# A change to a kernel

A Trainium2 kernel in raw Bass. Each change is traced through the code before it is run; then its result is given, and at the end why.

## The inputs

The reference program's inputs, by name, type and shape:

~~~text
x: float32 [3125, 64]
src: int32 [100000]
dst: int32 [100000]
edge_attr_2: float32 [100000, 2]
L0_gnn_W1: float32 [64, 64]
L0_gnn_a_src1: float32 [64]
L0_gnn_a_dst1: float32 [64]
L0_gnn_b1: float32 [64]
L0_gnn_W2: float32 [64, 64]
L0_gnn_a_src2: float32 [64]
L0_gnn_a_dst2: float32 [64]
L0_gnn_b2: float32 [64]
L1_gnn_W_fc: float32 [64, 64]
L1_gnn_W_attn: float32 [1, 386]
L1_gnn_W_edge: float32 [2, 2]
L1_gnn_W_e2n: float32 [64, 2]
L1_gnn_W_m1: float32 [64, 64]
L1_gnn_W_m2: float32 [64, 64]
L2_gnn_Wk: float32 [2, 64, 64]
L2_gnn_bk: float32 [2, 64]
L2_gnn_Wq: float32 [2, 64, 64]
L2_gnn_bq: float32 [2, 64]
L2_gnn_Wv: float32 [2, 64, 64]
L2_gnn_bv: float32 [2, 64]
L2_gnn_Ws: float32 [2, 64, 64]
L2_gnn_bs: float32 [2, 64]
L2_gnn_bias: float32 [2, 64]
L2_gnn_gamma: float32 [2, 64]
L2_gnn_beta: float32 [2, 64]
L3_gnn_W1: float32 [64, 128]
L3_gnn_b1: float32 [64]
L3_gnn_W2: float32 [64, 64]
L3_gnn_b2: float32 [64]
~~~

## The kernel

This version passes the check below. Parts that the changes do not touch are left out, as marked.

~~~python
import concourse.bass as bass
from concourse import mybir
from contextlib import ExitStack
f32 = mybir.dt.float32
i32 = mybir.dt.int32
u32 = mybir.dt.uint32
bf16 = mybir.dt.bfloat16
ALU = mybir.AluOpType
ACT = mybir.ActivationFunctionType
AX = mybir.AxisListType
P = 128
N, E, D = 3125, 100000, 64
TILES = -(-N // P)
# ... lines 14 to 16 left out
Q = 4
SPANS = -(-CHUNKS // Q)
U = 4
NG = -(-(SPANS + TILES - 1) // U) * U
VB = -(-NG * Q // P)
# ... lines 22 to 29 stand in the diff
BIG = 1e30
LN_EPS = 1e-5
BN_EPS = 1e-5
class At:
    def __init__(self, c, i=None):
        self.c, self.i = c, i
    def times(self, m, a=0):
        return self.c * m + a if self.i is None else self.i * (m * U) + (self.c * m + a)
    def rounds(self, m, a=0):
        return (self.c // U) * m + a if self.i is None else self.i * m + ((self.c // U) * m + a)
    @property
    def slot(self):
        return self.c % U
    def par(self, n):
        return self.c % n
def steps(e, stages):
    top = max(lag for lag, _ in stages)
    first = -(-(top + U) // U) * U
    def one(c, i=None):
        for lag, fn in stages:
            if i is not None or 0 <= c - lag < NG:
                fn(At(c - lag, i))
    for s in range(first):
        one(s)
    with e.Fori(0, (NG - first) // U) as i:
        for k in range(U):
            one(first + k, i)
    for s in range(NG, NG + top):
        one(s)
def build(nc, A, out):
    ctx = ExitStack()
    with ctx, nc.allow_non_contiguous_dma(reason="small columns and transposed weights"):
        def sb(name, shape, dt=f32):
            return ctx.enter_context(nc.sbuf_tensor(name, shape, dt))
# ... lines 64 to 66 left out
        def sem(name):
            if name not in made:
                made[name] = ctx.enter_context(nc.semaphore(name))
            return made[name]
# ... lines 71 to 82 left out
        def gate(e, who, s, val):
            if isinstance(val, int):
                if val > 0:
                    e.wait_ge(s, val)
            else:
                e.wait_ge(s, val)
                e.sem_inc(sem("passed_" + who), 1)
        def hold(e, s, val):
# ... lines 91 to 97 stand in the diff
        X1 = sb("X1", [P, TILES, D])
        TB = sb("TB", [P, TILES, 128])
# ... lines 100 to 106 stand in the diff
        XT = sb("XT", [D + 1, TILES * P])
        WAUG = [sb(f"WAUG{k}", [D + 1, w]) for k, w in enumerate([WT + 2] * 3 + [4 * D] * 2 + [2 * D])]
        WIN = sb("WIN", [D, 8, D])
        WTT = sb("WTT", [D, 6, D])
        W2T = sb("W2T", [D, D])
        AV = sb("AV", [D, 10])
# ... lines 113 to 121 left out
        CONST = sb("CONST", [P, 1])
        BN = sb("BN", [P, 4, D])
        ident = sb("ident", [P, P])
# ... lines 125 to 130 stand in the diff
        FLD = sb("FLD", [P, NF, VP])
        TVR = sb("TVR", [1, VP], i32)
        AS = sb("AS", [P, TILES])
        ATB = sb("ATB", [P, 3, TILES], bf16)
        zeros = sb("zeros", [P, P])
        RSTV = sb("RSTV", [P, VB, P])
        ENDV = sb("ENDV", [P, VB, P])
        PM = sb("PM", [P, VB, P])
        SMK = sb("SMK", [P, VB, P])
        HASR = sb("HASR", [1, VP])
        HASE = sb("HASE", [1, VP])
        CINS = sb("CINS", [P, 2, VB])
        CNT = sb("CNT", [P, 2, TILES])
        prep = ExitStack()
        def tmp(name, shape, dt=f32):
            return prep.enter_context(nc.sbuf_tensor(name, shape, dt))
        ioi = tmp("ioi", [P, P], i32)
        iop = tmp("iop", [P, 1], i32)
# ... lines 149 to 152 left out
        START = tmp("START", [P, 32])
        VT_F = tmp("VT_F", [P, 32])
        VT_I = tmp("VT_I", [P, 32], i32)
        VIO_I = tmp("VIO_I", [P, VB], i32)
        VIO = tmp("VIO", [P, VB])
        CMP = tmp("CMP", [P, VB, TILES - 1])
        TVP = tmp("TVP", [P, VB])
# ... lines 160 to 180 stand in the diff
        MSG = sb("MSG", [P, 2, Q, D])
        XS = MSG
        HT = sb("HT", [D, 2, Q * P])
        B = [pb(f"bank{k}", [P, 512]) for k in range(7)]
        BT = pb("bankT", [P, 1024], bf16)
        block = ctx.enter_context(nc.Block())
        AP_ATT = ["L0a", "L0b", "L1"]
        x_t = A["x"]
        def tiled(ap):
            return ap.rearrange("(t p) w -> p t w", p=P)
        KINDS = ["A", "A", "A", "B", "B", "C"]
        NA_BEFORE = [0, 1, 2, 3, 3, 3]
        ROUNDS = NG // U
        def grp(n, g, per=1, a=0):
# ... lines 195 to 206 stand in the diff
            def gather(g):
                gate(e, "pool", sem("idx_ready"), grp(n, g))
                for q in range(Q):
                    e.indirect_dma_start(
                        out=G[:, g.slot, q, 0:w], out_offset=None, in_=tabs[n][:, :],
                        in_offset=bass.IndirectOffsetOnAxis(ap=IDX[:, g.slot, q:q + 1], axis=0),
# ... lines 213 to 227 stand in the diff
            e.wait_ge(sem("parts_ready"), n + 1)
# ... lines 229 to 259 stand in the diff
        LASTR = XT[0:1, 0:VP]
        CARRY = XT[0:1, VP:2 * VP + 1]
        HALVES = [(0, 4), (4, VB)]
        def turn_blocks(e, src, b0, name):
            for h, (k0, k1) in enumerate(HALVES):
                for k in range(k0, k1):
                    mm = e.transpose(B[b0 + h][:, (k - k0) * P:(k - k0 + 1) * P], src(k), ident[:, :])
            mm.then_inc(sem(name), 1)
        def row_out(e, src, name):
            for h, (k0, k1) in enumerate(HALVES):
                for k in range(k0, k1):
                    mm = e.transpose(B[4 + h][0:1, (k - k0) * P:(k - k0 + 1) * P], src(k), ident[:, :])
            mm.then_inc(sem(name), 1)
        def row_in(e, src, name):
            for k in range(VB):
                mm = e.transpose(B[6][:, k:k + 1], src(k), ident[0:1, 0:1])
            mm.then_inc(sem(name), 1)
# ... lines 277 to 291 left out
        def act_segments(e, n):
            e.wait_ge(sem("scores_turned"), n + 1)
            for h, (k0, k1) in enumerate(HALVES):
                mm = e.activation(SV[:, k0:k1, :].rearrange("p k i -> p (k i)"), B[2 + h][:, 0:(k1 - k0) * P], ACT.Copy)
            mm.then_inc(sem("scores_in_rows"), 1)
# ... lines 297 to 299 left out
            for h, (k0, k1) in enumerate(HALVES):
                e.activation(FLD[:, F_M, k0 * P:k1 * P], B[h][:, 0:(k1 - k0) * P], ACT.Copy)
            e.wait_ge(sem("weights_back"), n + 1)
            for h, (k0, k1) in enumerate(HALVES):
                mm = e.activation(FLD[:, F_W, k0 * P:k1 * P], B[2 + h][:, 0:(k1 - k0) * P], ACT.Copy)
            mm.then_inc(sem("attention_ready"), 1)
# ... lines 306 to 312 stand in the diff
            e.wait_ge(sem("scores_in_rows"), n + 1)
            for k in range(VB):
                sc = e.tensor_tensor_scan(FV[:, k, :], RSTV[:, k, :], SV[:, k, :], -BIG, ALU.add, ALU.max)
            sc.then_inc(sem("prefix_done"), 1)
            e.wait_ge(sem("prefix_row"), n + 1)
            e.memset(CARRY[:, 0:1], -BIG)
            e.tensor_copy(LASTR[:, 0:4 * P], B[4][0:1, :])
            v(e.tensor_copy(LASTR[:, 4 * P:VP], B[5][0:1, 0:VP - 4 * P]))
            e.tensor_tensor_scan(CARRY[:, 1:VP + 1], HASR[:, :], LASTR, -BIG, ALU.add, ALU.max).then_inc(sem("prefix_carry"), 1)
            e.wait_ge(sem("prefix_cols"), n + 1)
            v(e.tensor_copy(CINS[:, 0, :], B[6][:, 0:VB]))
            v(e.tensor_tensor(MV, PM[:, :, :], CINS[:, 0, :].unsqueeze(2).to_broadcast([P, VB, P]), ALU.add))
            v(e.tensor_tensor(FV, MV, FV, ALU.max))
            for k in range(VB):
                sc = e.tensor_tensor_scan(MV[:, k, ::-1], ENDV[:, k, ::-1], FV[:, k, ::-1], -BIG, ALU.add, ALU.max)
            sc.then_inc(sem("suffix_done"), 1)
            e.wait_ge(sem("suffix_row"), n + 1)
            e.memset(CARRY[:, VP:VP + 1], -BIG)
            e.tensor_copy(LASTR[:, 0:4 * P], B[4][0:1, :])
            v(e.tensor_copy(LASTR[:, 4 * P:VP], B[5][0:1, 0:VP - 4 * P]))
            e.tensor_tensor_scan(XT[0:1, 2 * VP - 1:VP - 1:-1], HASE[:, ::-1], XT[0:1, VP - 1::-1], -BIG, ALU.add, ALU.max)\
                .then_inc(sem("suffix_carry"), 1)
            e.wait_ge(sem("suffix_cols"), n + 1)
            v(e.tensor_copy(CINS[:, 1, :], B[6][:, 0:VB]))
            v(e.tensor_tensor(FV, SMK[:, :, :], CINS[:, 1, :].unsqueeze(2).to_broadcast([P, VB, P]), ALU.add))
            v(e.tensor_tensor(MV, MV, FV, ALU.max))
            e.sem_inc(sem("maxima_done"), 1)
            v(e.tensor_tensor(FV, SV, MV, ALU.subtract))
            e.sem_inc(sem("exponents_done"), 1)
            e.wait_ge(sem("attention_ready"), n + 1)
# ... lines 343 to 362 stand in the diff
                mm.then_inc(sem("picked"), 1)
            return fn
# ... lines 365 to 371 stand in the diff
                steps(e, [(0, pe_spread(e, n, B[0])),
                          (1, pe_pick(e, n, D, lambda g, q: MSG[:, g.par(2), q, :], ("msg_ready", GATP[n])))])
# ... lines 374 to 386 stand in the diff
                    gate(e, "pe", sem("scanned"), grp(0, g, a=-1))
                    e.matmul(B[1][0:D, :], W2T[:, :], HT[:, g.par(2), :], start=True, stop=True).then_inc(sem("mlp_on_pe"), 1)
                def back(g):
                    gate(e, "pe", sem("scanned"), grp(0, g))
                    gate(e, "pe", sem("ends_copied"), grp(0, g, a=-1))
# ... lines 392 to 406 stand in the diff
            if kind == "A":
                steps(e, [(0, act_indices(e, n))])
            elif kind == "B":
                def gates(g):
                    gate(e, "act", sem("pre_ready"), grp(PREP[n], g))
                    gate(e, "act", sem("msg_ready"), grp(GATP[n], g, a=-2))
                    e.activation(SG[:, g.par(2), :, :], PR[:, g.par(2), :, :], ACT.Sigmoid).then_inc(sem("gate_ready"), 1)
                steps(e, [(0, act_indices(e, n)), (3, gates)])
            else:
                def hidden(g):
                    gate(e, "act", sem("pre_ready"), grp(2, g))
                    gate(e, "act", sem("hT_on_pe"), grp(0, g, a=-2))
                    e.activation(SG[:, g.par(2), :, :], PR[:, g.par(2), :, :], ACT.Relu).then_inc(sem("hidden_ready"), 1)
# ... lines 420 to 434 stand in the diff
                gate(e, "dve", sem("picked"), grp(n, g))
                hold(e, sem("sums_added"), grp(n, g, a=-1))
                e.tensor_tensor(ACC[:, bass.ds(t, 1), 0:w], ACC[:, bass.ds(t, 1), 0:w],
                                B[5 + g.par(2)][:, 0:w].unsqueeze(1), ALU.add).then_inc(sem("sums_added"), 1)
            return fn
        def one_hots(e, g, field, weight=None):
            for q in range(Q):
                vq = bass.ds(g.times(Q, q), 1)
                oh = e.tensor_scalar(OEF[:, g.par(2), q * P:(q + 1) * P], iotab[:, :], FLD[:, field, vq],
                                     None if weight is None else FLD[:, weight, vq], ALU.is_equal,
                                     *([] if weight is None else [ALU.mult]))
            oh.then_inc(sem("ohF_ready"), 1)
        def dve_pass(e, n):
            kind = KINDS[n]
            if kind == "A":
                def weigh(g):
                    gate(e, "dve", sem("picked"), grp(n, g, a=-2))
                    one_hots(e, g, F_DREL, F_W)
                def join(g):
# ... lines 454 to 460 stand in the diff
                if kind == "B":
                    gate(e, "dve", sem("gate_ready"), grp(GATP[n], g, a=-2))
                else:
                    gate(e, "dve", sem("hidden_ready"), grp(0, g, a=-2))
                hold(e, sem("spread_on_pe"), grp(PREP[n], g))
                e.tensor_tensor(PR[:, g.par(2), :, :], B[0][:, 0:Q * D].rearrange("p (q d) -> p q d", q=Q),
                                G[:, g.slot, :, 0:D], ALU.add).then_inc(sem("pre_ready"), 1)
            if kind == "B":
                def msg(g):
                    gate(e, "dve", sem("picked"), grp(n, g, a=-2))
                    one_hots(e, g, F_DREL)
# ... lines 472 to 483 stand in the diff
                        init = -BIG
# ... lines 485 to 537 stand in the diff
            x_in = sem("x_in")
            e.dma_start(DST_I, dst.rearrange("(p i) -> p i", p=125)).then_inc(sem("dst_in"), 16)
            e.wait_ge(sem("cleared"), 1)
            e.dma_start(X[:, 0:TILES - 1, :], x_t[0:(TILES - 1) * P, :].rearrange("(t p) w -> p t w", p=P)).then_inc(x_in, 16)
            e.dma_start(X[0:LASTN, TILES - 1, :], x_t[(TILES - 1) * P:N, :]).then_inc(x_in, 16)
            w_in = sem("weights_in")
            n = [0]
            def load(o, i):
                e.dma_start(o, i).then_inc(w_in, 16)
                n[0] += 16
            for c, nm in enumerate(["L0_gnn_W1", "L0_gnn_W2", "L1_gnn_W_fc", "L1_gnn_W_m1", "L1_gnn_W_m2"]):
                load(WIN[:, c, :], A[nm])
            load(WIN[:, 5:7, :].rearrange("o c d -> o (c d)"), A["L3_gnn_W1"])
            load(WIN[:, 7, :], A["L3_gnn_W2"])
            for c, nm in enumerate(["L0_gnn_a_src1", "L0_gnn_a_dst1", "L0_gnn_a_src2", "L0_gnn_a_dst2"]):
                load(AV[:, c:c + 1], A[nm].unsqueeze(1))
# ... lines 554 to 571 left out
        def act_prep(e):
            src, dst, attr = A["src"], A["dst"], A["edge_attr_2"]
# ... lines 574 to 605 left out
            e.dma_start(TVR[:, :].rearrange("o (k p) -> o k p", p=P), tv_d[:, :].unsqueeze(0)).then_inc(sem("walk_in"), 16)
        RECORD_PUTS = 20
        def pool_prep(e):
# ... lines 609 to 614 left out
            e.iota(VIO_I[:, :], [[P, VB]], base=0, channel_multiplier=1).then_inc(sem("iota_done"), 1)
            e.wait_ge(sem("record_in"), 16 * RECORD_PUTS)
            e.wait_ge(sem("walk_done"), 1)
            for k in range(VB):
                e.indirect_dma_start(out=REC_S[:, k, :], out_offset=None, in_=rec_d[:, :],
                                     in_offset=bass.IndirectOffsetOnAxis(ap=CVI[:, k:k + 1], axis=0)).then_inc(sem("records_in"), 16)
        def dve_prep(e, v):
            v(e.memset(X[:, TILES - 1, :], 0.0))
# ... lines 623 to 629 stand in the diff
                e.memset(WAUG[k][D:D + 1, 0:D], 0.0)
            e.memset(WAUG[5][D:D + 1, 0:D], 0.0)
            e.memset(START[:, 0:32], 0.0).then_inc(sem("cleared"), 1)
# ... lines 633 to 636 left out
            e.tensor_copy(iotab[:, :], ioi[:, :])
            e.tensor_copy(iotaf[:, :], ioi[:, :])
            e.tensor_copy(VIO[:, :], VIO_I[:, :])
            v(e.tensor_copy(iopf[:, :], iop[:, :]))
            e.tensor_scalar(identb[:, :], iotab[:, :], iopf[:, :], None, ALU.is_equal)
            v(e.tensor_scalar(ident[:, :], iotaf[:, :], iopf[:, :], None, ALU.is_equal))
            v(e.tensor_scalar(lastones[:, :], ones[:, :], iopf[:, :], float(LASTN), ALU.mult, ALU.mult))
            v(e.tensor_scalar(lastones[:, :], lastones[:, :], float(LASTN * LASTN), None, ALU.is_lt))
            e.sem_inc(sem("constants_done"), 1)
# ... lines 646 to 650 left out
            e.sem_inc(sem("starts_counted"), 1)
# ... lines 652 to 654 left out
            v(e.tensor_scalar(VT_F[:, :], VT_F[:, :], float(SPANS - 1), None, ALU.min))
            v(e.tensor_tensor(VT_F[:, :], VT_F[:, :], iotaf[:, 0:32], ALU.add))
            v(e.tensor_scalar(VT_F[:, :], VT_F[:, :], float(Q), None, ALU.mult))
            v(e.tensor_tensor(CMP[:, :, :], VIO[:, :].unsqueeze(2).to_broadcast([P, VB, TILES - 1]),
                              VT_F[:, 1:TILES].unsqueeze(1).to_broadcast([P, VB, TILES - 1]), ALU.is_ge))
            v(e.tensor_reduce(TVP[:, :], CMP[:, :, :], AX.X, ALU.add))
            v(e.scalar_tensor_tensor(out=CVF[:, :], in0=TVP[:, :], scalar=-float(Q), in1=VIO[:, :], op0=ALU.mult, op1=ALU.add))
            v(e.tensor_scalar(CVF[:, :], CVF[:, :], float(CHUNKS), None, ALU.min))
            e.tensor_copy(TVPI[:, :], TVP[:, :])
            v(e.tensor_copy(CVI[:, :], CVF[:, :]))
            e.sem_inc(sem("walk_done"), 1)
            e.wait_ge(sem("records_in"), 16 * VB)
            f = lambda k: VF[:, k, :, :]
            rec = lambda k: REC_S[:, :, k * P:(k + 1) * P]
            tv = TVP[:, :].unsqueeze(2).to_broadcast([P, VB, P])
# ... lines 670 to 699 stand in the diff
                for b0 in range(0, VB, 4):
                    e.wait_ge(sem("fields_on_pe"), r + 1)
                    w = min(4, VB - b0) * P
                    e.tensor_copy(FLD[:, fl, b0 * P:b0 * P + w], B[r % 2][:, 0:w]).then_inc(sem("fields_copied"), 1)
                    r += 1
            for k, row in enumerate([HASR, HASE]):
                e.wait_ge(sem("flags_row"), k + 1)
                e.tensor_copy(row[:, 0:4 * P], B[4][0:1, :])
                e.tensor_copy(row[:, 4 * P:VP], B[5][0:1, 0:VP - 4 * P]).then_inc(sem("flags_copied"), 1)
# ... lines 709 to 719 left out
            e.wait_ge(sem("weights_folded"), 1)
            for l in range(3):
                e.tensor_copy(WAUG[l][0:D, WT:WT + 2], B[5][0:D, 2 * l:2 * l + 2])
# ... lines 723 to 729 stand in the diff
            e.wait_ge(sem("fields_done"), 1)
            r = 0
            for fl in FIELDS:
                for b0 in range(0, VB, 4):
                    if r >= 2:
                        e.wait_ge(sem("fields_copied"), r - 1)
                    for b in range(b0, min(b0 + 4, VB)):
                        mm = e.transpose(B[r % 2][:, (b - b0) * P:(b - b0 + 1) * P], VF[:, fl, b, :], ident[:, :])
                    mm.then_inc(sem("fields_on_pe"), 1)
# ... lines 739 to 744 left out
            for k, c in enumerate([0, 1, 2, 5, 6, 7]):
                mm = e.transpose(B[4][0:D, k * D:(k + 1) * D], WIN[:, c, :], ident[0:D, 0:D])
            mm.then_inc(sem("weights_turned"), 1)
# ... lines 748 to 754 left out
            for k, (blk, wm) in enumerate([(1, 3), (2, 4), (4, 3), (5, 4)]):
                mm = e.matmul(B[6][:, 256 + k * D:256 + (k + 1) * D], AV[:, 4 + blk:5 + blk].to_broadcast([D, P]), WIN[:, wm, :],
                              start=True, stop=True)
            mm.then_inc(sem("weights_folded"), 1)
        WIDE = [WT + 2] * 3 + [4 * D] * 2 + [2 * D]
        PER = [512 // w for w in WIDE]
# ... lines 761 to 763 left out
        XIN = [X, X1, X, X, X1, X]
        def pe_project(e, n):
            e.wait_ge(sem("x_ready"), n + 1)
            for k in range(TURNS):
                if k >= 2:
                    e.wait_ge(sem("xT_copied"), n * TURNS + k - 1)
                for t in range(4 * k, min(4 * k + 4, TILES)):
                    mm = e.transpose(B[k % 2][0:D, (t % 4) * P:(t % 4 + 1) * P], XIN[n][:, t, :], ident[:, :])
                mm.then_inc(sem("xT_on_pe"), 1)
            if n == 0:
                e.wait_ge(sem("weights_ready"), 1)
            for k in range(PROJ[n]):
                last = min((k + 1) * PER[n], TILES) - 1
                e.wait_ge(sem("xT_copied"), n * TURNS + last // 4 + 1)
                if k >= 2:
                    e.wait_ge(sem("proj_copied"), PBASE[n] + k - 1)
                for t in range(k * PER[n], last + 1):
                    o = (t - k * PER[n]) * WIDE[n]
                    mm = e.matmul(B[2 + k % 2][:, o:o + WIDE[n]], XT[:, t * P:(t + 1) * P], WAUG[n][:, :], start=True, stop=True)
                mm.then_inc(sem("proj_on_pe"), 1)
        def act_project(e, n):
            for k in range(TURNS):
                e.wait_ge(sem("xT_on_pe"), n * TURNS + k + 1)
                w = (min(4 * k + 4, TILES) - 4 * k) * P
                e.activation(XT[0:D, k * 4 * P:k * 4 * P + w], B[k % 2][0:D, 0:w], ACT.Copy).then_inc(sem("xT_copied"), 1)
        def dve_project(e, v, n):
            for k in range(PROJ[n]):
                e.wait_ge(sem("proj_on_pe"), PBASE[n] + k + 1)
                t0, t1 = k * PER[n], min((k + 1) * PER[n], TILES)
                bank = B[2 + k % 2][:, 0:(t1 - t0) * WIDE[n]].rearrange("p (t w) -> p t w", w=WIDE[n])
                if KINDS[n] == "A":
                    e.tensor_copy(TB[:, t0:t1, 0:WT], bank[:, :, 0:WT])
                    e.tensor_copy(AS[:, t0:t1], bank[:, :, WT])
                    e.tensor_copy(KF[:, t0:t1, 0:1], bank[:, :, WT + 1:WT + 2]).then_inc(sem("proj_copied"), 1)
                elif KINDS[n] == "B":
                    e.tensor_copy(TB[:, t0:t1, :], bank[:, :, 0:2 * D])
                    e.tensor_copy(KF[:, t0:t1, :], bank[:, :, 2 * D:3 * D])
                    e.tensor_copy(ROOT[:, t0:t1, :], bank[:, :, 3 * D:4 * D]).then_inc(sem("proj_copied"), 1)
                else:
                    e.tensor_copy(TB[:, t0:t1, 0:D], bank[:, :, 0:D])
                    e.tensor_copy(KF[:, t0:t1, :], bank[:, :, D:2 * D]).then_inc(sem("proj_copied"), 1)
# ... lines 805 to 823 left out
            if n == 2:
                e.tensor_scalar(FLD[:, F_XW, :], FLD[:, F_A0, :], WES[:, 0:1], None, ALU.mult).then_inc(sem("edge_term"), 1)
# ... lines 826 to 828 left out
            e.memset(CONST[:, :], 0.0).then_inc(sem("parts_ready"), 1)
# ... lines 830 to 835 left out
        def sums_pe(e, src, bank, o, masked):
            for t in range(TILES):
                lhs = lastones if masked and t == TILES - 1 else ones
                mm = e.matmul(bank[:, o:o + D], lhs[:, :], src[:, t, :], start=(t == 0), stop=(t == TILES - 1))
            mm.then_inc(sem("summed"), 1)
# ... lines 841 to 853 left out
        def moments(e, v):
            for s in range(2):
                v(e.tensor_tensor(T1[:, :, :], Z, per_node(CNT[:, s, :]), ALU.mult))
                e.sem_inc(sem("weighted_z"), 1)
                e.wait_ge(sem("summed"), s + 1)
            v(e.tensor_scalar(MU[:, :, :].rearrange("p s d -> p (s d)"), B[4][:, 0:2 * D], 1.0 / E, None, ALU.mult))
            for s in range(2):
# ... lines 861 to 864 left out
                e.sem_inc(sem("powers_z"), 1)
# ... lines 866 to 873 left out
            e.sem_inc(sem("moments_in"), 1)
# ... lines 875 to 889 left out
        def layernorm(e, v, last_n):
# ... lines 891 to 897 left out
            e.sem_inc(sem("ln_var"), 1)
# ... lines 899 to 904 left out
        def dve_finish(e, v, n):
            e.wait_ge(sem("sums_added"), (n + 1) * NG)
            nv = lambda k: NV[:, k, :]
            if n < 2:
# ... lines 909 to 919 left out
                e.sem_inc(sem("self_in"), 1)
# ... lines 921 to 945 left out
            elif n < 5:
# ... lines 947 to 949 left out
                e.sem_inc(sem("bn_in"), 1)
# ... lines 951 to 954 left out
                e.sem_inc(sem("bn_sq"), 1)
                e.wait_ge(sem("summed"), 6 + 2 * l + 2)
                v(e.tensor_scalar(BN[:, 1, :], B[5][:, 0:D], 1.0 / N, BN_EPS, ALU.mult, ALU.add))
                e.sem_inc(sem("bn_var"), 1)
# ... lines 959 to 971 left out
            e.sem_inc(sem("x_ready"), 1)
# ... lines 973 to 990 left out
            pool_prep(e)
            for n in range(6):
                pool_pass(e, n)
# ... lines 994 to 1000 stand in the diff
            e.wait_ge(sem("x_ready"), 7)
            e.dma_start(out[0:(TILES - 1) * P, :].rearrange("(t p) w -> p t w", p=P), X[:, 0:TILES - 1, :]).then_inc(sem("result_out"), 16)
            e.dma_start(out[(TILES - 1) * P:N, :], X[0:LASTN, TILES - 1, :]).then_inc(sem("result_out"), 16)
            e.wait_ge(sem("result_out"), 32)
# ... lines 1005 to 1011 stand in the diff
                if n == 2:
                    pe_moments(e)
                if KINDS[n] == "A":
                    pe_scores(e, n)
                    pe_segments(e, n)
                pe_pass(e, n)
                pe_finish(e, n)
# ... lines 1019 to 1025 stand in the diff
                    act_moments(e)
                if KINDS[n] == "A":
                    act_segments(e, n)
                act_pass(e, n)
                act_finish(e, n)
        @block.vector
# ... lines 1032 to 1039 stand in the diff
            for n in range(6):
                dve_project(e, v, n)
                if KINDS[n] == "A":
                    dve_scores(e, n)
# ... lines 1044 to 1046 left out
_INS = ["x", "src", "dst", "edge_attr_2", "L0_gnn_W1", "L0_gnn_a_src1", "L0_gnn_a_dst1", "L0_gnn_b1", "L0_gnn_W2",
# ... lines 1048 to 1066 left out
~~~

## The check

Each version is built for the chip and then run in the instruction-level simulator with its race detector on. The run must end, and the outputs must be finite and agree with the reference within bounds. A version can fail by a data race, a semaphore race, a deadlock, NaN or inf, wrong values, a read of memory that it has not written, or a refusal by the build. The simulator fills memory that was never written with NaN and refuses most reads of bytes that still belong to an earlier tile.

## Change 1, to the kernel above

~~~diff
--- before.py
+++ after.py
@@ -22,8 +22,7 @@
 VP = VB * P
 REC = 6 * P
 NF = 11
-F_SRC, F_DREL, F_EREL, F_RST, F_A0, F_A1, F_M, F_XW, F_SHI, F_DHI, F_SLO = range(NF)
-F_D, F_W, F_S = F_DHI, F_DHI, F_SLO
+F_SRC, F_DREL, F_EREL, F_A0, F_A1, F_M, F_XW, F_SHI, F_W, F_SLO, F_S = range(NF)
 WT = D + 1
 WA = WT + 3
 TW = [WT, WT, WT, 2 * D, 2 * D, D]
@@ -91,7 +90,7 @@
             if not isinstance(val, int) or val > 0:
                 e.wait_ge(s, val)
         rec_d = nc.dram_tensor("rec_d", [CHUNKS + 1, REC], i32)
-        ohT_d = nc.dram_tensor("ohT_d", [NG, P, 2 * Q * P], bf16)
+        rows_d = nc.dram_tensor("rows_d", [3, VP * P], bf16)
         tv_d = nc.dram_tensor("tv_d", [VB, P], i32)
         tabs = [nc.dram_tensor(f"tab{k}_d", [TILES * P, w], f32) for k, w in enumerate(TW)]
         X = sb("X", [P, TILES, D])
@@ -100,7 +99,7 @@
         KF = sb("KF", [P, TILES, D])
         KS = sb("KS", [P, TILES, 3, D], bf16)
         ROOT = sb("ROOT", [P, TILES, D])
-        ACC = sb("ACC", [P, TILES, WA])
+        ACC = sb("ACC", [P, TILES, WA + 1])
         T1 = sb("T1", [P, TILES, D])
         T2 = sb("T2", [P, TILES, D])
         NV = sb("NV", [P, 8, TILES])
@@ -125,6 +124,7 @@
         identb = sb("identb", [P, P], bf16)
         ones = sb("ones", [P, P])
         lastones = sb("lastones", [P, P])
+        onesb = sb("onesb", [P, 1], bf16)
         iotab = sb("iotab", [P, P], bf16)
         iotaf = sb("iotaf", [P, P])
         iopf = sb("iopf", [P, 1])
@@ -160,21 +160,22 @@
         TVPI = tmp("TVPI", [P, VB], i32)
         CVF = tmp("CVF", [P, VB])
         CVI = tmp("CVI", [P, VB], u32)
+        RB = tmp("RB", [P, 3, VB, P], bf16)
         PADR = tmp("PADR", [1, REC + 1], i32)
         REC_S = flat(FLD)[:, 0:VB * REC].bitcast(i32).rearrange("p (v r) -> p v r", r=REC)
-        VF = tmp("VF", [P, NF, VB, P])
+        VF = tmp("VF", [P, NF - 1, VB, P])
         prep.close()
         IDX = sb("IDX", [P, U, Q], u32)
-        RS4 = sb("RS4", [P, U, Q])
         G = sb("G", [P, U, Q, 128])
-        OT = sb("OT", [P, U, 2 * Q * P], bf16)
-        OHD = sb("OHD", [P, 2, Q, P], bf16)
-        OHS = sb("OHS", [P, 2, Q, P], bf16)
-        HID = sb("HID", [P, 2, Q, 32], bf16)
+        ROWB = sb("ROWB", [P, U, 2 * Q * P], bf16)
+        OT = sb("OT", [P, 2, 2 * Q * P], bf16)
+        OHC = sb("OHC", [P, 4, Q * P], bf16)
+        OHD = OHC[:, 0:2, :].rearrange("p a (q i) -> p a q i", q=Q)
+        OHS = OHC[:, 2:4, :].rearrange("p a (q i) -> p a q i", q=Q)
+        RSTB = OHC[0:D, :, :]
         HIS = sb("HIS", [P, 2, Q, TILES], bf16)
-        PRD = sb("PRD", [P, Q, 3, TILES])
+        PRD = sb("PRD", [P, Q, TILES])
         OEF = sb("OEF", [P, 2, Q * P])
-        MS = sb("MS", [D, 2, Q * P])
         SO = sb("SO", [D, 2, Q * P])
         PR = sb("PR", [P, 2, Q, D])
         SG = sb("SG", [P, 2, Q, D])
@@ -195,12 +196,11 @@
             return g.times(per, n * NG * per + per + a * per)
         def ring(n, g, per):
             return g.rounds(per, n * ROUNDS * per + per)
-        MASKP = 0
         GATP = [None, None, None, 0, 1, None]
         PREP = [None, None, None, 0, 1, 2]
         def rows_free(n, g, a):
             return {"A": ("picked", grp(n, g, a=a)), "B": ("msg_ready", grp(GATP[n] or 0, g, a=a)),
-                    "C": ("hT_on_pe", grp(0, g, a=a))}[KINDS[n]]
+                    "C": ("pre_ready", grp(2, g, a=a))}[KINDS[n]]
         def pool_pass(e, n):
             w = TW[n]
             e.wait_ge(sem("table_written"), 16 * (n + 1))
@@ -213,15 +213,26 @@
                     ).then_inc(sem(f"rows_in{g.slot}"), 16)
             steps(e, [(0, gather)])
         def sp_stream(e, n):
+            w = 2 if KINDS[n] == "A" else 1
+            def load(g):
+                gate(e, "sp", sem("ohT_ready"), grp(n, g, a=-U))
+                at = bass.ds(g.times(Q * P), Q * P)
+                e.dma_start(ROWB[:, g.slot, 0:w * Q * P].rearrange("p (r i) -> p r i", r=w),
+                            rows_d[0:w, at].unsqueeze(0).to_broadcast([P, w, Q * P])).then_inc(sem(f"row_in{g.slot}"), 16)
+                if KINDS[n] == "C":
+                    gate(e, "sp", sem("scanned"), grp(0, g, a=-U))
+                    e.dma_start(RSTB[:, g.slot, :].unsqueeze(1),
+                                rows_d[2:3, at].unsqueeze(0).to_broadcast([D, 1, Q * P])).then_inc(sem(f"reset_in{g.slot}"), 16)
+            steps(e, [(0, load)])
+        def dve_hot(e, n):
             w = 2 * Q * P if KINDS[n] == "A" else Q * P
-            def load(g):
-                if KINDS[n] == "A":
-                    gate(e, "sp", sem("scores_on_pe"), grp(n, g, a=-U))
-                else:
-                    gate(e, "sp", sem("spread_on_pe"), grp(PREP[n], g, a=-U))
-                e.dma_start(OT[:, g.slot, 0:w].unsqueeze(1),
-                            ohT_d[bass.ds(g.times(1), 1), :, 0:w].rearrange("g p f -> p g f")).then_inc(sem(f"ohT_in{g.slot}"), 16)
-            steps(e, [(0, load)])
+            used = ("scores_on_pe", n) if KINDS[n] == "A" else ("spread_on_pe", PREP[n])
+            def hot(g):
+                gate(e, "dve", sem(used[0]), grp(used[1], g, a=-2))
+                hold(e, sem(f"row_in{g.slot}"), ring(n, g, 16))
+                e.tensor_scalar(OT[:, g.par(2), 0:w], ROWB[:, g.slot, 0:w], iopf[:, :], None, ALU.is_equal)\
+                    .then_inc(sem("ohT_ready"), 1)
+            return hot
         def tile_of(e, g):
             return e.value_load(TVR[0:1, bass.ds(g.times(Q), 1)], min_val=0, max_val=TILES - 1)
         def pe_scores(e, n):
@@ -229,31 +240,32 @@
             def fn(g):
                 bank = B[g.par(2)]
                 t = tile_of(e, g)
-                gate(e, "pe", sem(f"ohT_in{g.slot}"), ring(n, g, 16))
+                gate(e, "pe", sem("ohT_ready"), grp(n, g))
                 gate(e, "pe", sem("score_read"), grp(n, g, a=-2))
                 for q in range(Q):
-                    e.matmul(bank[:, 3 * q:3 * q + 3], OT[:, g.slot, q * P:(q + 1) * P],
-                             KS[:, bass.ds(t, 1), :, 0:1].rearrange("p a k o -> p (a k o)"), start=True, stop=True)
-                    mm = e.matmul(bank[:, 16 + 3 * TILES * q:16 + 3 * TILES * (q + 1)], OT[:, g.slot, (Q + q) * P:(Q + q + 1) * P],
-                                  ATB[:, :, :].rearrange("p k t -> p (k t)"), start=True, stop=True)
+                    cand = bank[:, TILES * q:TILES * (q + 1)]
+                    for k in range(3):
+                        e.matmul(cand, OT[:, g.par(2), (Q + q) * P:(Q + q + 1) * P], ATB[:, k, :], start=(k == 0), stop=False)
+                    for k in range(3):
+                        mm = e.matmul(cand, OT[:, g.par(2), q * P:(q + 1) * P],
+                                      KS[:, bass.ds(t, 1), k, 0:1].rearrange("p a o -> p (a o)").to_broadcast([P, TILES]),
+                                      start=False, stop=(k == 2))
                 mm.then_inc(sem("scores_on_pe"), 1)
             steps(e, [(0, fn)])
         def dve_scores(e, n):
-            def fn(g):
-                bank = B[g.par(2)]
+            def own_tile(g):
                 vs = bass.ds(g.times(Q), Q)
                 e.tensor_tensor(HIS[:, 0, :, :], FLD[:, F_SHI, vs].unsqueeze(2).to_broadcast([P, Q, TILES]),
                                 iotaf[:, 0:TILES].unsqueeze(1).to_broadcast([P, Q, TILES]), ALU.is_equal).then_inc(sem("tile_hot"), 1)
                 gate(e, "dve", sem("scores_on_pe"), grp(n, g))
                 hold(e, sem("tile_hot"), grp(n, g))
-                e.tensor_tensor(PRD[:, :, :, :], bank[:, 16:16 + 3 * TILES * Q].rearrange("p (q k t) -> p q k t", q=Q, k=3),
-                                HIS[:, 0, :, :].unsqueeze(2).to_broadcast([P, Q, 3, TILES]), ALU.mult).then_inc(sem("own_tile"), 1)
-                e.tensor_reduce(FLD[:, F_D, vs], bank[:, 0:3 * Q].rearrange("p (q k) -> p q k", k=3), AX.X, ALU.add)
-                hold(e, sem("own_tile"), grp(n, g))
-                e.tensor_reduce(FLD[:, F_S, vs], PRD[:, :, :, :].rearrange("p q k t -> p q (k t)"), AX.X, ALU.add)\
-                    .then_inc(sem("score_read"), 1)
-            steps(e, [(0, fn)])
-            e.wait_ge(sem("score_read"), (n + 1) * NG)
+                e.tensor_tensor(PRD[:, :, :], B[g.par(2)][:, 0:TILES * Q].rearrange("p (q t) -> p q t", q=Q),
+                                HIS[:, 0, :, :], ALU.mult).then_inc(sem("score_read"), 1)
+                hold(e, sem("score_read"), grp(n, g))
+                e.tensor_reduce(FLD[:, F_S, vs], PRD[:, :, :], AX.X, ALU.add)
+            steps(e, [(0, dve_hot(e, n)), (1, own_tile)])
+            e.memset(CONST[:, :], 0.0).then_inc(sem("scores_made"), 1)
+            e.wait_ge(sem("scores_made"), n + 1)
         SV = ROOT[:, :, :].rearrange("p t d -> p (t d)")[:, 0:VP].rearrange("p (k i) -> p k i", k=VB)
         FV = T1[:, :, :].rearrange("p t d -> p (t d)")[:, 0:VP].rearrange("p (k i) -> p k i", k=VB)
         MV = T2[:, :, :].rearrange("p t d -> p (t d)")[:, 0:VP].rearrange("p (k i) -> p k i", k=VB)
@@ -306,7 +318,6 @@
         def dve_segments(e, v, n):
             slope = [0.2, 0.2, 0.01][n]
             s = FLD[:, F_S, :]
-            v(e.tensor_tensor(s, s, FLD[:, F_D, :], ALU.add))
             v(e.tensor_tensor(s, s, FLD[:, F_XW, :], ALU.add))
             v(e.scalar_tensor_tensor(out=s, in0=s, scalar=slope, in1=s, op0=ALU.mult, op1=ALU.max))
             e.sem_inc(sem("scores_ready"), 1)
@@ -343,20 +354,24 @@
         def pe_spread(e, n, bank):
             def fn(g):
                 t = tile_of(e, g)
-                gate(e, "pe", sem(f"ohT_in{g.slot}"), ring(n, g, 16))
+                gate(e, "pe", sem("ohT_ready"), grp(n, g))
                 gate(e, "pe", sem("pre_ready"), grp(PREP[n], g, a=-1))
                 for q in range(Q):
                     for k in range(3):
-                        mm = e.matmul(bank[:, q * D:(q + 1) * D], OT[:, g.slot, q * P:(q + 1) * P],
+                        mm = e.matmul(bank[:, q * D:(q + 1) * D], OT[:, g.par(2), q * P:(q + 1) * P],
                                       KS[:, bass.ds(t, 1), k, :].rearrange("p a w -> p (a w)"),
                                       start=(k == 0), stop=(k == 2))
                 mm.then_inc(sem("spread_on_pe"), 1)
             return fn
-        def pe_pick(e, n, w, src, ready):
+        def pe_pick(e, n, w, src, ready, counting=False):
             def fn(g):
                 gate(e, "pe", sem(ready[0]), grp(ready[1], g))
                 gate(e, "pe", sem("ohF_ready"), grp(n, g))
                 gate(e, "pe", sem("sums_added"), grp(n, g, a=-2))
+                if counting:
+                    gate(e, "pe", sem("counts_hot"), grp(0, g))
+                    for q in range(Q):
+                        e.matmul(B[5 + g.par(2)][:, w:w + 1], OHD[:, g.par(2), q, :], onesb[:, :], start=(q == 0), stop=(q == Q - 1))
                 for q in range(Q):
                     mm = e.matmul(B[5 + g.par(2)][:, 0:w], OEF[:, g.par(2), q * P:(q + 1) * P], src(g, q),
                                   start=(q == 0), stop=(q == Q - 1))
@@ -365,7 +380,15 @@
         def pe_pass(e, n):
             kind = KINDS[n]
             if kind == "A":
-                steps(e, [(0, pe_pick(e, n, WA, lambda g, q: G[:, g.slot, q, 0:WA], ("rows_whole", n)))])
+                pick = pe_pick(e, n, WA, lambda g, q: G[:, g.slot, q, 0:WA], ("rows_whole", n), counting=(n == 0))
+                def count(g):
+                    gate(e, "pe", sem("counts_hot"), grp(0, g))
+                    first, last = g.i is None and g.c == 0, g.i is None and g.c == NG - 1
+                    for q in range(Q):
+                        mm = e.matmul(B[0][:, 0:TILES], OHS[:, g.par(2), q, :], HIS[:, g.par(2), q, :],
+                                      start=(first and q == 0), stop=(last and q == Q - 1))
+                    mm.then_inc(sem("counted"), 1)
+                steps(e, [(0, pick), (1, count)] if n == 0 else [(0, pick)])
                 return
             e.wait_ge(sem("parts_ready"), n + 1)
             if kind == "B":
@@ -374,13 +397,9 @@
             else:
                 def turn(g):
                     gate(e, "pe", sem("hidden_ready"), grp(0, g))
-                    gate(e, "pe", sem("masks_ready"), grp(0, g))
-                    gate(e, "pe", sem("hT_copied"), grp(0, g, a=-1))
+                    gate(e, "pe", sem("hT_copied"), grp(0, g, a=-2))
                     for q in range(Q):
-                        e.matmul(B[2][0:D, q * P:(q + 1) * P], RS4[:, g.slot, q:q + 1].to_broadcast([P, D]),
-                                 ident[:, :], start=True, stop=True)
-                    for q in range(Q):
-                        mm = e.transpose(B[3][0:D, q * P:(q + 1) * P], SG[:, g.par(2), q, :], ident[:, :])
+                        mm = e.transpose(B[2 + g.par(2)][0:D, q * P:(q + 1) * P], SG[:, g.par(2), q, :], ident[:, :])
                     mm.then_inc(sem("hT_on_pe"), 1)
                 def mlp(g):
                     gate(e, "pe", sem("hT_copied"), grp(0, g))
@@ -392,15 +411,13 @@
                     for q in range(Q):
                         mm = e.transpose(B[4][:, q * D:(q + 1) * D], SO[:, g.par(2), q * P:(q + 1) * P], ident[0:D, 0:D])
                     mm.then_inc(sem("back_on_pe"), 1)
-                steps(e, [(2, mlp), (1, turn), (0, pe_spread(e, n, B[0])), (3, back),
-                          (4, pe_pick(e, n, D, lambda g, q: XS[:, g.par(2), q, :], ("ends_copied", 0)))])
+                steps(e, [(3, mlp), (0, pe_spread(e, n, B[0])), (2, turn), (4, back),
+                          (5, pe_pick(e, n, D, lambda g, q: XS[:, g.par(2), q, :], ("ends_copied", 0)))])
         def act_indices(e, n):
             def fn(g):
                 free, val = rows_free(n, g, -U)
                 gate(e, "act", sem(free), val)
                 e.activation(IDX[:, g.slot, :], FLD[:, F_SRC, bass.ds(g.times(Q), Q)], ACT.Copy).then_inc(sem("idx_ready"), 1)
-                if KINDS[n] == "C":
-                    e.activation(RS4[:, g.slot, :], FLD[:, F_RST, bass.ds(g.times(Q), Q)], ACT.Copy).then_inc(sem("masks_ready"), 1)
             return fn
         def act_pass(e, n):
             kind = KINDS[n]
@@ -420,15 +437,13 @@
                 def hT(g):
                     gate(e, "act", sem("hT_on_pe"), grp(0, g))
                     gate(e, "act", sem("mlp_on_pe"), grp(0, g, a=-2))
-                    gate(e, "act", sem("scanned"), grp(0, g, a=-2))
-                    e.activation(MS[:, g.par(2), :], B[2][0:D, :], ACT.Copy)
-                    e.activation(HT[:, g.par(2), :], B[3][0:D, :], ACT.Copy).then_inc(sem("hT_copied"), 1)
+                    e.activation(HT[:, g.par(2), :], B[2 + g.par(2)][0:D, :], ACT.Copy).then_inc(sem("hT_copied"), 1)
                 def ends(g):
                     gate(e, "act", sem("back_on_pe"), grp(0, g))
                     gate(e, "act", sem("picked"), grp(n, g, a=-2))
                     e.activation(XS[:, g.par(2), :, :], B[4][:, 0:Q * D].rearrange("p (a w) -> p a w", a=Q), ACT.Copy)\
                         .then_inc(sem("ends_copied"), 1)
-                steps(e, [(0, act_indices(e, n)), (3, hidden), (3, hT), (5, ends)])
+                steps(e, [(0, act_indices(e, n)), (4, hidden), (5, hT), (7, ends)])
         def dve_add(e, n, w):
             def fn(g):
                 t = tile_of(e, g)
@@ -454,7 +469,25 @@
                     gate(e, "dve", sem(f"rows_in{g.slot}"), ring(n, g, 64))
                     e.tensor_copy(G[:, g.slot, :, WT:WA],
                                   FLD[:, F_A0:F_M + 1, bass.ds(g.times(Q), Q)].rearrange("p f v -> p v f")).then_inc(sem("rows_whole"), 1)
-                steps(e, [(0, weigh), (0, join), (1, dve_add(e, n, WA))])
+                def counts(g):
+                    gate(e, "dve", sem("counted"), grp(0, g, a=-2))
+                    vs = bass.ds(g.times(Q), Q)
+                    for q in range(Q):
+                        vq = bass.ds(g.times(Q, q), 1)
+                        e.tensor_scalar(OHD[:, g.par(2), q, :], iotab[:, :], FLD[:, F_DREL, vq], None, ALU.is_equal)
+                        e.tensor_scalar(OHS[:, g.par(2), q, :], iotab[:, :], FLD[:, F_SLO, vq], None, ALU.is_equal)
+                    e.tensor_tensor(HIS[:, g.par(2), :, :], FLD[:, F_SHI, vs].unsqueeze(2).to_broadcast([P, Q, TILES]),
+                                    iotaf[:, 0:TILES].unsqueeze(1).to_broadcast([P, Q, TILES]), ALU.is_equal)\
+                        .then_inc(sem("counts_hot"), 1)
+                if n == 0:
+                    steps(e, [(0, counts), (0, weigh), (0, join), (1, dve_add(e, n, WA + 1))])
+                    e.wait_ge(sem("counted"), NG)
+                    e.tensor_copy(CNT[:, 0, :], B[0][:, 0:TILES]).then_inc(sem("degrees_done"), 1)
+                    e.wait_ge(sem("sums_added"), NG)
+                    e.tensor_copy(CNT[:, 1, :], ACC[:, :, WA]).then_inc(sem("degrees_done"), 1)
+                    e.wait_ge(sem("degrees_done"), 2)
+                else:
+                    steps(e, [(0, weigh), (0, join), (1, dve_add(e, n, WA))])
                 return
             def pre(g):
                 gate(e, "dve", sem(f"rows_in{g.slot}"), ring(n, g, 64))
@@ -472,12 +505,13 @@
                     hold(e, sem("gate_ready"), grp(GATP[n], g))
                     e.tensor_tensor(MSG[:, g.par(2), :, :], SG[:, g.par(2), :, :], G[:, g.slot, :, D:2 * D],
                                     ALU.mult).then_inc(sem("msg_ready"), 1)
-                steps(e, [(1, msg), (0, pre), (2, dve_add(e, n, D))])
+                steps(e, [(0, dve_hot(e, n)), (2, msg), (1, pre), (3, dve_add(e, n, D))])
             else:
                 def scan(g):
                     p, o = g.par(2), 1 - g.par(2)
                     gate(e, "dve", sem("picked"), grp(n, g, a=-2))
                     one_hots(e, g, F_EREL)
+                    gate(e, "dve", sem(f"reset_in{g.slot}"), ring(0, g, 16))
                     gate(e, "dve", sem("mlp_on_pe"), grp(0, g))
                     gate(e, "dve", sem("back_on_pe"), grp(0, g, a=-2))
                     if g.i is None and g.c == 0:
@@ -485,53 +519,9 @@
                     else:
                         init = SO[:, o, Q * P - 1:Q * P]
                         hold(e, sem("scanned"), grp(0, g, a=-1))
-                    e.tensor_tensor_scan(SO[:, p, :], MS[:, p, :], B[1][0:D, :], init, ALU.add, ALU.max)\
+                    e.tensor_tensor_scan(SO[:, p, :], RSTB[:, g.slot, :], B[1][0:D, :], init, ALU.add, ALU.max)\
                         .then_inc(sem("scanned"), 1)
-                steps(e, [(2, scan), (0, pre), (4, dve_add(e, n, D))])
-        def dve_index(e):
-            def build_oh(g):
-                gate(e, "dve", sem("idx_on_pe"), g.times(1, 1 - 2))
-                for q in range(Q):
-                    v = bass.ds(g.times(Q, q), 1)
-                    e.tensor_scalar(OHD[:, g.par(2), q, :], iotab[:, :], FLD[:, F_DREL, v], None, ALU.is_equal)
-                    e.tensor_scalar(OHS[:, g.par(2), q, :], iotab[:, :], FLD[:, F_SLO, v], None, ALU.is_equal)
-                    e.tensor_scalar(HIS[:, g.par(2), q, :], iotab[:, 0:TILES], FLD[:, F_SHI, v], None, ALU.is_equal)
-                    oh = e.tensor_scalar(HID[:, g.par(2), q, :], iotab[:, 0:32], FLD[:, F_DHI, v], None, ALU.is_equal)
-                oh.then_inc(sem("oh_built"), 1)
-            steps(e, [(0, build_oh)])
-            e.wait_ge(sem("idx_on_pe"), NG)
-            e.tensor_copy(CNT[:, 0, :], B[0][:, 0:TILES])
-            e.tensor_copy(CNT[:, 1, :], B[1][:, 0:TILES]).then_inc(sem("degrees_done"), 1)
-        def pe_index(e):
-            def count(g):
-                gate(e, "pe", sem("oh_built"), g.times(1, 1))
-                gate(e, "pe", sem("ohT_copied"), g.times(1, 0))
-                first, last = g.i is None and g.c == 0, g.i is None and g.c == NG - 1
-                for q in range(Q):
-                    e.transpose(BT[:, q * P:(q + 1) * P], OHD[:, g.par(2), q, :], identb[:, :])
-                    e.transpose(BT[:, (Q + q) * P:(Q + q + 1) * P], OHS[:, g.par(2), q, :], identb[:, :])
-                for q in range(Q):
-                    e.matmul(B[0][:, 0:TILES], OHS[:, g.par(2), q, :],
-                             HIS[:, g.par(2), q, :],
-                             start=(first and q == 0), stop=(last and q == Q - 1))
-                    mm = e.matmul(B[1][:, 0:32], OHD[:, g.par(2), q, :], HID[:, g.par(2), q, :],
-                                  start=(first and q == 0), stop=(last and q == Q - 1))
-                mm.then_inc(sem("idx_on_pe"), 1)
-            steps(e, [(1, count)])
-        def act_index(e):
-            def evac(g):
-                gate(e, "act", sem("idx_on_pe"), g.times(1, 1))
-                gate(e, "act", sem(f"ohT_out{g.slot}"), g.rounds(16))
-                e.activation(OT[:, g.slot, :], BT[:, :], ACT.Copy).then_inc(sem("ohT_copied"), 1)
-            steps(e, [(0, evac)])
-        def sp_index(e):
-            def store(g):
-                gate(e, "sp", sem("ohT_copied"), g.times(1, 1))
-                e.dma_start(ohT_d[bass.ds(g.times(1), 1), :, :].rearrange("g p f -> p g f"),
-                            OT[:, g.slot, :].unsqueeze(1)).then_inc(sem(f"ohT_out{g.slot}"), 16)
-            steps(e, [(0, store)])
-            for k in range(U):
-                e.wait_ge(sem(f"ohT_out{k}"), 16 * ROUNDS)
+                steps(e, [(0, dve_hot(e, n)), (4, scan), (1, pre), (6, dve_add(e, n, D))])
         FULL = CHUNKS - 1
         def sp_prep(e):
             dst = A["dst"]
@@ -623,7 +613,9 @@
             e.memset(XT[D:D + 1, :], 1.0)
             e.memset(ones[:, :], 1.0)
             e.memset(zeros[:, :], 0.0)
+            e.memset(onesb[:, :], 1.0)
             e.memset(FLD[:, F_XW, :], 0.0)
+            e.memset(FLD[:, F_S, :], 0.0)
             for k in range(3):
                 e.memset(WAUG[k][:, D:WT], 0.0)
                 e.memset(WAUG[k][D:D + 1, WT:WT + 2], 0.0)
@@ -670,30 +662,33 @@
             HII = REC_S[:, :, 2 * P:3 * P]
             e.tensor_copy(f(F_SRC), rec(0))
             e.tensor_copy(f(F_DREL), rec(1))
-            e.tensor_copy(f(F_RST), rec(2))
+            e.tensor_copy(f(F_M), rec(2))
             e.tensor_copy(f(F_EREL), rec(3))
             e.tensor_copy(f(F_A0), REC_S[:, :, 4 * P:6 * P].bitcast(f32).rearrange("p v (k a) -> p v k a", a=2)[:, :, :, 0])
             v(e.tensor_copy(f(F_A1), REC_S[:, :, 4 * P:6 * P].bitcast(f32).rearrange("p v (k a) -> p v k a", a=2)[:, :, :, 1]))
-            e.tensor_tensor(f(F_RST), f(F_DREL), f(F_RST), ALU.not_equal)
+            e.tensor_tensor(f(F_M), f(F_DREL), f(F_M), ALU.not_equal)
             e.tensor_tensor(f(F_EREL), f(F_DREL), f(F_EREL), ALU.is_equal)
             v(e.tensor_scalar(HII, f(F_SRC), -(P / 2 - 0.5), 1.0 / P, ALU.add, ALU.mult))
             v(e.tensor_copy(f(F_SHI), HII))
             v(e.tensor_scalar(f(F_SLO), f(F_SHI), -float(P), None, ALU.mult))
             v(e.tensor_tensor(f(F_SLO), f(F_SLO), f(F_SRC), ALU.add))
-            v(e.tensor_scalar(f(F_DHI), tv, -float(P), None, ALU.mult))
-            v(e.tensor_tensor(f(F_DREL), f(F_DREL), f(F_DHI), ALU.add))
+            v(e.tensor_scalar(f(F_W), tv, -float(P), None, ALU.mult))
+            v(e.tensor_tensor(f(F_DREL), f(F_DREL), f(F_W), ALU.add))
             e.tensor_scalar(ENDV[:, :, :], f(F_EREL), 0.0, -BIG, ALU.is_equal, ALU.mult)
             v(e.scalar_tensor_tensor(out=f(F_EREL), in0=f(F_EREL), scalar=20000.0, in1=f(F_DREL), op0=ALU.mult, op1=ALU.add))
-            e.tensor_scalar(RSTV[:, :, :], f(F_RST), -BIG, None, ALU.mult)
-            v(e.tensor_scalar(f(F_RST), f(F_RST), -BIG, None, ALU.mult))
+            e.tensor_scalar(RSTV[:, :, :], f(F_M), -BIG, None, ALU.mult)
+            v(e.tensor_scalar(f(F_M), f(F_M), -BIG, None, ALU.mult))
             for k in range(VB):
                 e.tensor_tensor_scan(PM[:, k, :], zeros[:, :], RSTV[:, k, :], 0.0, ALU.add, ALU.min)
                 v(e.tensor_tensor_scan(SMK[:, k, ::-1], zeros[:, :], ENDV[:, k, ::-1], 0.0, ALU.add, ALU.min))
             v(e.tensor_scalar(f(F_XW), f(F_DREL), 0.0, None, ALU.is_lt))
-            v(e.tensor_scalar(f(F_DHI), f(F_DREL), float(P), None, ALU.is_ge))
-            v(e.tensor_tensor(f(F_XW), f(F_XW), f(F_DHI), ALU.add))
+            v(e.tensor_scalar(f(F_W), f(F_DREL), float(P), None, ALU.is_ge))
+            v(e.tensor_tensor(f(F_XW), f(F_XW), f(F_W), ALU.add))
             v(e.scalar_tensor_tensor(out=f(F_SHI), in0=f(F_XW), scalar=1000.0, in1=f(F_SHI), op0=ALU.mult, op1=ALU.add))
-            v(e.scalar_tensor_tensor(out=f(F_DHI), in0=f(F_XW), scalar=1000.0, in1=tv, op0=ALU.mult, op1=ALU.add))
+            e.tensor_copy(RB[:, 0, :, :], f(F_DREL))
+            e.tensor_copy(RB[:, 1, :, :], f(F_SLO))
+            v(e.tensor_copy(RB[:, 2, :, :], f(F_M)))
+            e.sem_inc(sem("rows_built"), 1)
             e.sem_inc(sem("fields_done"), 1)
             r = 0
             for fl in FIELDS:
@@ -723,7 +718,7 @@
             e.tensor_copy(WES[:, :], B[6][:, 0:2 + 2 * D])
             v(e.tensor_copy(UV[:, :, :].rearrange("p c d -> p (c d)"), B[6][:, 256:512]))
             e.sem_inc(sem("weights_ready"), 1)
-        FIELDS = [F_SRC, F_DREL, F_EREL, F_RST, F_A0, F_A1, F_SHI, F_DHI, F_SLO]
+        FIELDS = [F_SRC, F_DREL, F_EREL, F_A0, F_A1, F_SHI, F_SLO]
         def pe_prep(e):
             e.wait_ge(sem("starts_counted"), 1)
             e.matmul(B[0][:, 0:32], ones[0:125, :], START[0:125, :], start=True, stop=True).then_inc(sem("starts_summed"), 1)
@@ -994,7 +989,10 @@
         @block.sync
         def _(e):
             sp_prep(e)
-            sp_index(e)
+            e.wait_ge(sem("rows_built"), 1)
+            for f in range(3):
+                e.dma_start(rows_d[f:f + 1, :].rearrange("o (k v i) -> v (o k) i", k=VB, v=P), RB[:, f, :, :]).then_inc(sem("rows_stored"), 16)
+            e.wait_ge(sem("rows_stored"), 48)
             for n in range(6):
                 sp_table(e, n)
                 sp_stream(e, n)
@@ -1005,7 +1003,6 @@
         @block.tensor
         def _(e):
             pe_prep(e)
-            pe_index(e)
             e.wait_ge(sem("walk_in"), 16)
             for n in range(6):
                 pe_project(e, n)
@@ -1019,7 +1016,6 @@
         @block.scalar
         def _(e):
             act_prep(e)
-            act_index(e)
             for n in range(6):
                 act_project(e, n)
                 if n == 2:
@@ -1032,8 +1028,6 @@
         def _(e):
             v = Own(e, "dve_done")
             dve_prep(e, v)
-            dve_index(e)
-            e.wait_ge(sem("degrees_done"), 1)
             e.wait_ge(sem("x_in"), 32)
             e.wait_ge(sem("walk_in"), 16)
             e.sem_inc(sem("x_ready"), 1)
~~~

### Trace

1. The diff, in order.
- Fields: `F_RST`, `F_DHI` and `F_D` go; `F_W`=8, `F_SLO`=9 and `F_S`=10 become separate; `F_XW`=6.
- `ohT_d` becomes `rows_d` [3, VP*P] bf16. `ACC` is one column wider; `onesb` and `RB` are added; `VF` loses one field.
- After `prep.close()`: `ROWB` has 4 slots, `OT` 2, and `OHC` holds `OHD`/`OHS`, with alias `RSTB`. `PRD` shrinks; `MS`, `RS4`, `HID` go.
- `rows_free` for C now uses `pre_ready`.
- `sp_stream` broadcasts rows (`row_in*`, `reset_in*`); `dve_hot` builds `OT` (`ohT_ready`).
- Scores accumulate six matmuls per q in B[0]/B[1]; `scores_made` ends the pass.
- Pass 0 counts degrees in B[0] and in column WA of B[5]/B[6] (`counts_hot`, `counted`).
- Pass C turns into B[2+par], with new lags.
- The index pass goes; prep builds and stores `RB`; `FIELDS` falls to 7.

2. Sizes. TILES=25. With CHUNKS taken as 782 (its line is omitted), SPANS=196, NG=220, VB=7, VP=896, ROUNDS=55. The unrolled heads in `steps` stay multiples of U: tops 1, 3, 5, 6, 7 give first = 8, 8, 12, 12, 12.

3. Does a renumbered field hit `REC_S`? `REC_S` covers words 0..5375 of `FLD` (7*768). The early memsets touch `F_XW` from 6*896=5376 and `F_S` from 8960. Neither overlaps, the first by exactly nothing to spare. `VF` has indices 0..9, and the highest use is `F_SLO`=9. `F_A0:F_M+1` is 3..5, three adjacent fields for WT:WA. `F_S` columns 880..895, which no group writes, hold zero from the memset.

4. `RB` layout. `VIO_I` makes entry [p,k] walk index k*128+p. The store `"o (k v i) -> v (o k) i"` sends RB[v,f,k,i] to k*16384+v*128+i, so chunk v sits at v*128. Group g reads 512*g to 512*g+511; the last ends at 112640, within 114688. Bf16 holds 0..255 exactly and rounding cannot bring a value of 128 or more, or a negative one, into 0..127. The masks are about -1e30 or zero.

5. `RB` lies in memory reused after `prep.close()`. Who may overwrite it before the store reads it? SP waits `rows_stored` 48 before any `row_in`. On DVE the first overlay write printed is `hot(0)` into `OT`, behind `hold(e, sem(f"row_in{g.slot}")...)`; `HIS` and `PRD` come later in that queue. ACT's `IDX` follows `act_segments`, later still. `rows_built` follows `v(e.tensor_copy(RB[:, 2...` so the copies are complete.

6. ROWB ring. Load g waits `ohT_ready` ≥ n*220+g-3. For g=4 in pass 0 that is 1, hot(0). For g=0 in pass 1 it is 217, hot(216), the same slot. `row_in0` expects 16, 32, ..., then 55*16+16 at pass 1. Only one DMA per slot semaphore is in flight, because hot consumed the previous full 16. `OT[par]` is rewritten after scores or spread of g-2.

7. Score arithmetic. Per q, `cand` takes 25 columns, 100 in all. The first matmul has start=True, and previous q groups are complete when it clears bits; the Trainium skill's PSUM page says only bits, not data, are cleared. Six terms give a_src[t]+a_dst for every t; the `HIS` one-hot keeps one. Padding has SHI near 1000, so it gives 0. The moving operand broadcasts one bf16 column with step 0 to 25, in SBUF. `score_read` rises after the product reads PSUM; the reduce holds on it. PE g waits `score_read` g-2. `scores_made` sits on a later DVE instruction, hence after the last reduce.

8. Pass 0 counting. DVE step s: counts(s) needs counted(s-2), performed in PE step s-1 after pick(s-1), whose inputs DVE produced in step s-1. No cycle. `OHD` of g-2 was read by pick(g-2), before count(g-2). B[0] has start only at c=0 and stop only in the tail at c=219, in range(220,221), since lag 1; no other printed matmul writes B[0] during the pass. In B[5+par] the count group closes before the data group starts; its clear leaves column WA's data. The sum gate precedes both.

9. `ACC[:, :, WA]` is accumulated. Its initial clearing is in an omitted line before or near `parts_ready`; whether it covers the new column cannot be read here. `CNT` is written after `counted` 220 and `sums_added` 220, then `degrees_done` 2 is awaited, before later passes reuse `HIS` and `ACC`.

10. Pass B deadlock? DVE s: hot(s) wants spread(s-2); msg(s-2) wants gate_ready(s-2), from ACT with pre(s-2) and index gate msg(s-3), both from DVE s-1; pre(s-1) wants spread(s-1), which follows pick(s-3) on PE. spread(s) follows pick(s-2), which needs msg(s-2), earlier in DVE s. The chain falls backward.

11. Pass C: could SP block? load(s) issues the row DMA first, then waits scanned(s-4). DVE s runs hot(s), then scan(s-4). SP reached load(s) after scanned(s-5), from DVE s-1. With the DMA order reversed this would lock; as printed `row_in` precedes the gate. scan(s-4) needs reset_in(s-4), gated on scanned(s-8).

12. PE step s: mlp(s-3) needs scanned(s-4) and hT_copied(s-3). The scan needs mlp(s-4), PE s-1. ACT's hT(s-3) needs turn(s-3), PE s-1, and its preceding hidden(s-2) needs pre(s-2), DVE s-1. spread(s) needs pre(s-1), which needs hidden(s-3) and spread(s-1). turn(s-2) needs hidden(s-2). pick(s-5) needs ends(s-5), whose back(s-5) is PE s-1, and sums(s-7). All earlier.

13. C buffers. B[2+par] is rewritten after hT_copied(g-2), HT after mlp(g-2), SG after hT_on_pe(g-2), PR after hidden(g-2), SO after back(g-2), RSTB after scanned(g-4). `G` is read only by `pre`, so `pre_ready` at g-4 is enough. At g=0 the wait is 437, pass 4's pre(216), though msg(216) reads the slot later; ACT reaches this after `act_project(5)`, behind `x_ready`, so pass 4 is over. `RSTB` over `OHD`/`OHS`: those were last read in pass 0, covered by `counted`.

14. Operands: the scan takes one SBUF bf16 and one PSUM fp32 input, both at partition 0; one PSUM tensor input only. `iopf` is a [P,1] scalar. `onesb` is memset in prep.

15. Space. The later region shrinks: 8192+4096+4096 added against 8192+4096+4096+512+64+800 removed, about 1.3 KiB less. The prep region grows by 5376-3584=1792 bytes. The absolute total needs omitted allocations, so it cannot be formed.

16. The printed lines show no fault. The riskiest new access is the reuse of `RB`'s bytes while its store reads them, closed by `e.wait_ge(sem("rows_stored"), 48)` ahead of the first `row_in`; next is pass C's SP order, closed by issuing the row DMA before the `scanned` gate. Residual doubt rests on the `ACC` clearing and the space total. The forecast is a pass.

Verdict before the run: it passes the check (chance of passing: 82 in 100).

### Result

The version passed the check.

## Why change 1 passed

A near version read memory that it had not written, or went out of bounds:

~~~text
RuntimeError: Attempt to read data for sbuf tensor FLD (id: 46) accessed memory that's partially uninitialized
~~~

From that version to this one:

~~~diff
--- before.py
+++ after.py
@@ -616,4 +616,5 @@
             e.memset(onesb[:, :], 1.0)
             e.memset(FLD[:, F_XW, :], 0.0)
+            e.memset(FLD[:, F_S, :], 0.0)
             for k in range(3):
                 e.memset(WAUG[k][:, D:WT], 0.0)
~~~

The easiest place to break is the new field `F_S`. Before the change `F_D, F_W, F_S = F_DHI, F_DHI, F_SLO`, and `FIELDS` held `F_DHI` and `F_SLO`, so the prep copies filled all of VP for the score field. Now `F_S` has its own index 10 and is not in `FIELDS`. Its only per-group writer is `e.tensor_reduce(FLD[:, F_S, vs], PRD[:, :, :], AX.X, ALU.add)`, with `vs` four columns wide. With NG=220 (taking CHUNKS as 782) that writes columns 0 to 879, while VP is 896.

`dve_segments` takes `s = FLD[:, F_S, :]` and reads all 896. The line `e.memset(FLD[:, F_S, :], 0.0)` supplies columns 880 to 895. `REC_S` ends at word 5375 and `F_S` starts at 8960, so the record load neither fills nor disturbs them.

The near version differs only by that memset, and its run stops on `FLD` "partially uninitialized". The message names no instruction; the reader is likely `v(e.tensor_tensor(s, s, FLD[:, F_XW, :], ALU.add))`, the first full-width read of the field. The rule, that a version can fail by a read of memory that it has not written, comes from the stated check and the message. `F_W`, also new and outside `FIELDS`, is written at full width in `act_segments` before use.

On a chip. No chip run of this version is shown, and a pass in the simulator leaves that open.

The trace in hindsight. Step 3 decided it: "`F_S` columns 880..895, which no group writes, hold zero from the memset". It did not quote the full-width read in `dve_segments` that makes those columns matter, and step 16 named the reuse of `RB`'s bytes as the riskiest access instead.

Step 2 guessed CHUNKS, step 9 left the clearing of `ACC[:, :, WA]` to omitted lines, and step 15 could not form the space total. The pass settles, for the build and simulator, that the space fits and that the counts column brings no unwritten read and no value error beyond the bounds. The lock in step 11 with the two DMAs reversed was not run.

To carry over. When a field that shared a fully loaded buffer gets storage of its own, compare the columns its remaining writers cover (here NG*Q = 880) with those a whole-field reader takes (VP = 896), and find the line that writes the rest.
